# A change to a kernel

A Trainium2 kernel in raw Bass. Each change is traced through the code before it is run; then its result is given, and at the end why.

## The inputs

From the reference program:

~~~python
kernel_name = 'mk_flamingo_gated_d2_seqx_r4_fdd3f1'
~~~

The reference program's inputs, by name, type and shape:

~~~text
x: float32 [32, 128, 256]
ctx_1024: float32 [32, 128, 256]
mask_BxS2_ik0: int32 [32, 128]
g_xattn: float32 [2]
g_ffn: float32 [2]
L0_xattn_Wq: float32 [256, 256]
L0_xattn_bq: float32 [256]
L0_xattn_Wk: float32 [256, 256]
L0_xattn_bk: float32 [256]
L0_xattn_Wv: float32 [256, 256]
L0_xattn_bv: float32 [256]
L0_xattn_Wo: float32 [256, 256]
L0_xattn_bo: float32 [256]
L0_ffn_Wr: float32 [256, 8]
L0_ffn_br: float32 [8]
L0_ffn_W_up: float32 [4, 256, 682]
L0_ffn_b_up: float32 [4, 682]
L0_ffn_W_down: float32 [8, 682, 256]
L0_ffn_b_down: float32 [8, 256]
L1_xattn_w_sim: float32 [768]
L1_xattn_b_sim: float32 [1]
L1_xattn_W_qv: float32 [1024, 256]
L1_xattn_b_qv: float32 [256]
L1_ffn_wg: float32 [256, 8]
L1_ffn_W: float32 [8, 256, 256]
L1_ffn_b: float32 [8, 256]
~~~

## The kernel

This version passes the check below. Parts that the changes do not touch are left out, as marked.

~~~python
import numpy as np
import concourse.bass as bass
from concourse import mybir
from contextlib import ExitStack
F32 = mybir.dt.float32
BF16 = mybir.dt.bfloat16
I32 = mybir.dt.int32
ALU = mybir.AluOpType
ACT = mybir.ActivationFunctionType
AX = mybir.AxisListType
REDUCE_MAX = bass.bass_isa.ReduceOp.max
P = 128
BATCHES, SEQ, D = 32, 128, 256
TOKENS = BATCHES * SEQ
QUAD = 4
QT = QUAD * P
QUADS = TOKENS // QT
HALVES = D // P
# ... lines 19 to 24 left out
class Semaphores:
# ... lines 26 to 29 left out
    def new(self, name):
        self.made.append(self.nc.alloc_semaphore(name))
# ... lines 32 to 39 left out
def setup(nc, S, T):
    with ExitStack() as ctx:
        sem = ctx.enter_context(Semaphores(nc)).new
        mask_i = ctx.enter_context(nc.sbuf_tensor("mask_i", [BATCHES, SEQ], I32))
        mask_add = ctx.enter_context(nc.sbuf_tensor("mask_add", [BATCHES, SEQ], BF16))
        ones_row = ctx.enter_context(nc.sbuf_tensor("ones_row", [BATCHES, SEQ], BF16))
        gates = ctx.enter_context(nc.sbuf_tensor("gates", [P, 4], F32))
        loaded, made, masked, stored, tanhed = (sem(n) for n in
            ("su_loaded", "su_made", "su_masked", "su_stored", "su_tanhed"))
# ... lines 49 to 79 left out
def project_qkv(nc, S, T):
    with ExitStack() as ctx:
        sb = lambda n, s, d=F32: ctx.enter_context(nc.sbuf_tensor(n, s, d))
        sem = ctx.enter_context(Semaphores(nc)).new
        ident = S["ident"]
# ... lines 85 to 92 left out
        vareps = sb("vareps", [P, QUAD])
        rstd = sb("rstd", [P, QUAD])
# ... lines 95 to 98 left out
        banks = [ctx.enter_context(nc.psum_tensor(f"pa{i}", [P, 512], F32)) for i in range(8)]
        ps_x, ps_c, ps_q, ps_k = banks[0:2], banks[2:4], banks[4:6], banks[6:8]
# ... lines 101 to 104 left out
        stats_s, moments_s, rstd_s, xn_s = (sem(n) for n in ("pa_stats", "pa_moments", "pa_rstd", "pa_xn"))
# ... lines 106 to 155 left out
            def statistics(q, par, n16):
                dve.wait_ge(x_in_s[par], n16)
                for t in range(QUAD):
                    nc.vector.bn_stats(stats[:, t, :], x_in[par][:, t, :]).then_inc(stats_s, 1)
                settle(nc, S, dve, stats_s, q * QUAD + QUAD)
                for t in range(QUAD):
                    ins = nc.vector.bn_aggr(moments[:, t, :], stats[:, t, :])
                ins.then_inc(moments_s, 1)
# ... lines 164 to 277 left out
TILES = TOKENS // P
# ... lines 279 to 304 left out
def attention(nc, S, T):
    ROWS, SHIFTED, HALF = 3 * HD + 1, 3 * HD + 3, 64
    PAIRS = HEADS // 2
    with ExitStack() as ctx:
        sb = lambda n, s, d=F32: ctx.enter_context(nc.sbuf_tensor(n, s, d))
        sem = ctx.enter_context(Semaphores(nc)).new
        ident, ident_b = S["ident"], S["ident_b"]
# ... lines 312 to 331 left out
        vareps, rstd = sb("b_vareps", [P, 1]), sb("b_rstd", [P, 1])
        xnT = sb("b_xnT", [P, HALVES, P])
        ps = [ctx.enter_context(nc.psum_tensor(f"pb{i}", [P, 512], F32)) for i in range(8)]
        ps_s, ps_st, ps_ctx, ps_ctxT = ps[0:2], ps[2:4], ps[4], ps[5]
        ps_aT, ps_nmT = ps[6][:, 0:D], ps[6][0:2 * HEADS, D:D + P // 2].bitcast(BF16)
        ps_o, ps_xnT = ps[7][:, 0:D], ps[7][:, D:2 * D]
        ps_lg, ps_key = ps_ctxT[:, 0:EXPERTS], ps_ctxT[:, 0:2 * BATCHES]
        w_s, thbo_s, wide_s, ones_s, mask_s, chain, key_ps, key_s = (sem("pb_" + n) for n in (
            "w", "thbo", "wide", "ones", "mask", "chain", "key_ps", "key"))
# ... lines 341 to 362 left out
        def _(sp):
            def load_stacks(q):
# ... lines 365 to 367 left out
                for half in range(2):
                    at = half * HALF
# ... lines 370 to 393 left out
            ones = T["ones_row"][0:PAIRS * QT].rearrange("(a h t) -> a h t", a=1, h=PAIRS)
# ... lines 395 to 431 left out
        def _(pool):
            G = nc.gpsimd
# ... lines 434 to 455 left out
            G.tensor_scalar(bo[:], bo[:], S["tanh_g"][:, 0:1], None, ALU.mult).then_inc(thbo_s, 1)
# ... lines 457 to 477 left out
        def _(dve):
# ... lines 479 to 491 left out
            def row_max(t, u):
                dve.wait_ge(s_ps, 2 * t + u + 1)
                if t >= 1 and u == 0:
                    dve.wait_ge(nm_s, t)
                for b in range(2):
                    h = b * PAIRS + 4 * u
                    V.tensor_reduce(neg_max[:, h:h + 4], ps_s[b][:].rearrange("p (h k) -> p h k", h=4),
                                    AX.X, ALU.max, negate=True).then_inc(max_s, 1)
# ... lines 500 to 510 left out
            def residual(t):
                dve.wait_ge(o_ps, t + 1)
                dve.wait_ge(xb_s, t + 1)
                if t >= 4:
                    dve.wait_ge(x1_out[t // 2 % 2], 16 * (t // 4))
                    dve.wait_ge(xn_s, t - 3)
                V.scalar_tensor_tensor(x1[t // 2 % 2][:, t % 2, :], ps_o, S["tanh_g"][:, 0:1], x_res[t // QUAD % 2][:, t % QUAD, :],
                                       ALU.mult, ALU.add).then_inc(x1_s, 1)
            def statistics(t):
                dve.wait_ge(x1_s, t + 1)
                V.bn_stats(stats[:], x1[t // 2 % 2][:, t % 2, :]).then_inc(stats_s, 1)
                settle(nc, S, dve, stats_s, t + 1)
                if t >= 2:
                    dve.wait_ge(ve_s, t - 1)
                V.bn_aggr(moments[t % 2][:], stats[:]).then_inc(mom_s, 1)
# ... lines 526 to 534 left out
                V.tensor_tensor(S["logits"][:, t, :], ps_lg, br[:], ALU.add).then_inc(lg_s, 1)
# ... lines 536 to 552 left out
        def _(act):
            A = nc.scalar
# ... lines 555 to 561 left out
            for s in range(0, END):
# ... lines 563 to 570 left out
                if is_tile(s):
                    for u in range(2):
# ... lines 573 to 575 left out
                        for b in range(2):
                            A.activation(probs[2 * u + b][:], ps_st[b][:].rearrange("p (h q) -> p h q", h=4), ACT.Exp,
                                         bias=key_cols[:, 1, s:s + 1], scale=key_cols[:, 0, s:s + 1]).then_inc(exp_s, 1)
# ... lines 579 to 591 left out
        def _(pe):
            M = nc.tensor
# ... lines 594 to 705 left out
def route_top_k(nc, S, T):
    E, TT, N = EXPERTS, TOK_T, EXPERTS * TOK_T
    with ExitStack() as ctx:
        sb = lambda n, s, d=F32: ctx.enter_context(nc.sbuf_tensor(n, s, d))
        sem = ctx.enter_context(Semaphores(nc)).new
# ... lines 711 to 741 left out
        ps = [ctx.enter_context(nc.psum_tensor(f"pc{i}", [P, 512], F32)) for i in range(5)]
        ps_k, ps_n, ps_t, ps_c, ps_i = ps
# ... lines 744 to 799 left out
        def _(dve):
# ... lines 801 to 823 left out
            with dve.Fori(0, ROUNDS // UNROLL) as r:
                for u in range(UNROLL):
# ... lines 826 to 830 left out
                    for c in range(3):
                        V.tensor_scalar(junk[:, c, :], keys[:], cand[:, c:c + 1].bitcast(F32), None, ALU.is_ge, ALU.add,
                                        accum_out=count_f[:, c:c + 1]).then_inc(cnt_s, 1)
# ... lines 834 to 836 left out
                    V.tensor_scalar(reached[:], ps_n[:, 0:3], CAP - 0.5, None, ALU.is_ge, ALU.add,
                                    accum_out=n_reached[:]).then_inc(reach_s, 1)
# ... lines 839 to 911 left out
            nc.tensor.transpose(ps_t[:, 0:E], thr_row[:], S["ident"][0:E, 0:E]).then_inc(thrT_s, 1)
# ... lines 913 to 934 left out
def expert_choice_ffn(nc, S, T):
# ... lines 936 to 938 left out
    ST = CAP // P
    with ExitStack() as ctx:
        sb = lambda n, s, d=F32: ctx.enter_context(nc.sbuf_tensor(n, s, d))
        sem = ctx.enter_context(Semaphores(nc)).new
        ident = S["ident"]
        rows = [sb(f"rows{i}", [P, ST, ROW0]) for i in range(2)]
# ... lines 945 to 951 left out
        banks = [ctx.enter_context(nc.psum_tensor(f"pd{i}", [P, 512], F32)) for i in range(8)]
# ... lines 953 to 958 left out
        one_s, t_ps, gT_s, gate_s, u_ps, mid_s, y_ps, y_s, b_in = (sem("pd_" + n) for n in (
# ... lines 960 to 967 left out
        def _(sp):
            sp.wait_ge(one_s, 2)
            def emit(g, first, last):
# ... lines 971 to 975 left out
                sp.dma_start(b_up[:, 0:MT - 1], T["b_up"][bass.ds(g, 1), 0:(MT - 1) * P].rearrange("a (m p) -> p (a m)", p=P),
                             allow_slow_non_contiguous=True).then_inc(b_in, 16)
                sp.dma_start(b_up[0:LAST, MT - 1:MT], T["b_up"][bass.ds(g, 1), (MT - 1) * P:].rearrange("a p -> p a"),
                             allow_slow_non_contiguous=True).then_inc(b_in, 16)
# ... lines 980 to 1045 left out
        def _(act):
            act.wait_ge(one_s, 2)
            def emit(g, first, last):
                for par in range(2):
# ... lines 1050 to 1055 left out
                    for m in range(MT):
# ... lines 1057 to 1060 left out
                        nc.scalar.activation(mid[par][m][0:n, :], ps_u[(par * MT + m) % 4][0:n, :], ACT.Silu,
                                             bias=b_up[0:n, m:m + 1]).then_inc(mid_s, 1)
# ... lines 1063 to 1108 left out
def deep_steps(engine, emit, head, tail):
    for k in range(-head, 8):
        emit(Step(0, k))
    with engine.Fori(2, TILES // 4 - 1) as base:
        for k in range(4):
            emit(Step(base, k))
    for k in range(4 + tail):
# ... lines 1116 to 1130 stand in the diff
        c_in = [sb(f"dc_in{i}", [P, QUAD, D]) for i in range(3)]
        stats, stats4 = sb("d_stats", [P, QUAD, 6]), sb("d_stats4", [P, QUAD, 6])
# ... lines 1133 to 1138 stand in the diff
        encT = two("encT", [P, HALVES, QT])
        encW, cT = sb("encW", [P, HALVES, QT]), sb("d_cT", [P, HALVES, QT])
        neg_max, row_sum, inv = two("d_neg_max", [P, QUAD]), two("d_row_sum", [P, QUAD]), sb("d_inv", [P, QUAD])
        a_w, a_n, aT = two("a_w", [P, QUAD, P]), sb("a_n", [P, QUAD, P]), sb("d_aT", [P, QUAD, P])
        v = sb("d_v", [P, QUAD])
        v_top, v_sum, v_inv = sb("d_v_top", [QUAD, 1]), sb("d_v_sum", [QUAD, 1]), sb("d_v_inv", [QUAD, 1])
# ... lines 1145 to 1154 stand in the diff
        base_i, base = sb("r_base_i", [P, QUAD, E], I32), sb("r_base", [P, QUAD, E])
# ... lines 1156 to 1176 stand in the diff
        x_t = T["resid"].rearrange("(t p) d -> p t d", p=P)
        c_t = T["ctx"].rearrange("(t p) d -> p t d", p=P)
        out_t = T["out"].rearrange("(t p) d -> p t d", p=P)
        FIRST, LAST = -2, QUADS + 3
        is_quad = lambda q: 0 <= q < QUADS
        tiles_of = lambda q: slice(q * QUAD, (q + 1) * QUAD)
        over_d = lambda m: m.unsqueeze(1).broadcast_to([P, QUAD, D])
        dma16 = lambda q: 16 * (q // 3 + 1)
        @block.sync
        def _(sp):
            def load_x(q):
# ... lines 1188 to 1190 left out
                sp.dma_start(x_in[q % 3][:], x_t[:, tiles_of(q), :]).then_inc(x_in_s[q % 3], 16)
            def load_c(q):
                if q >= 3:
                    sp.wait_ge(hq_ps, q - 2)
                sp.dma_start(c_in[q % 3][:], c_t[:, tiles_of(q), :]).then_inc(c_in_s[q % 3], 16)
            load_x(0)
            load_c(0)
            sp.dma_start(w1_row[:], T["w_sim"][0:D].partition_broadcast(P)).then_inc(w_s, 16)
            sp.dma_start(w_sim[:], T["w_sim"].rearrange("(w h p) -> p w h", p=P, h=HALVES), allow_slow_non_contiguous=True).then_inc(w_s, 16)
            sp.dma_start(b_sim[:], T["b_sim"].partition_broadcast(P)).then_inc(w_s, 16)
            sp.dma_start(b_qv[:], T["b_qv"].partition_broadcast(P)).then_inc(w_s, 16)
# ... lines 1202 to 1208 stand in the diff
                if is_quad(s + 3):
# ... lines 1210 to 1216 stand in the diff
            sp.wait_ge(stored_s, 16 * QUADS)
        @block.gpsimd
        def _(pool):
            G = nc.gpsimd
            G.memset(ones[:], 1.0).then_inc(tab_s, 1)
            G.iota(rev_i[:], [[0, QUAD], [-1, E]], base=E, channel_multiplier=0).then_inc(tab_s, 1)
            G.iota(base_i[:], [[0, QUAD], [CAP, E]], base=-DROPPED, channel_multiplier=0).then_inc(tab_s, 1)
# ... lines 1224 to 1234 stand in the diff
                pool.wait_ge(ve4_s, q + 1)
                G.tensor_tensor(rows[:, tiles_of(q), D + 1], vareps4[:], S["minus_half"][:], ALU.pow).then_inc(rstd4_s, 1)
# ... lines 1237 to 1243 stand in the diff
                if s == -1:
                    pool.wait_ge(w_s, 80)
                    G.tensor_scalar(b_qv[:], b_qv[:], S["tanh_g"][:, 1:2], None, ALU.mult).then_inc(thb_s, 1)
                    pool.wait_ge(thb_s, 1)
# ... lines 1248 to 1254 stand in the diff
                    pool.wait_ge(enc_s, QUAD * (u + 1))
                    if u >= 1:
                        pool.wait_ge(s1_s, QUAD * u)
# ... lines 1258 to 1263 stand in the diff
                    for t in range(u * QUAD, (u + 1) * QUAD):
# ... lines 1265 to 1284 stand in the diff
            def row_max(q):
                dve.wait_ge(sim_ps, q + 1)
                V.tensor_reduce(neg_max[q % 2][:], ps_s[:].rearrange("p (t j) -> p t j", t=QUAD), AX.X, ALU.max, negate=True).then_inc(max_s, 1)
                dve.wait_ge(s1_s, QUAD * (q + 1))
# ... lines 1289 to 1298 stand in the diff
            def weights_of_keys(q):
                dve.wait_ge(exp_s, QUAD * (q + 1))
                V.reciprocal(inv[:], row_sum[q % 2][:]).then_inc(inv_s, 1)
                dve.wait_ge(inv_s, q + 1)
                V.tensor_tensor(a_n[:], a_w[q % 2][:], inv[:].unsqueeze(2).broadcast_to([P, QUAD, P]), ALU.mult).then_inc(an_s, 1)
            def top_of_rows(q):
                dve.wait_ge(vt_ps, q + 1)
                V.tensor_reduce(v_top[:], ps_m[0:QUAD, 0:P], AX.X, ALU.max, negate=True).then_inc(vtop_s, 1)
            def weights_of_rows(q):
                dve.wait_ge(vexp_s, q + 1)
                V.reciprocal(v_inv[:], v_sum[:]).then_inc(vinv_s, 1)
                dve.wait_ge(vinv_s, q + 1)
                V.tensor_scalar(v_row[:], v_exp[:], v_inv[:], None, ALU.mult).then_inc(vrow_s, 1)
# ... lines 1312 to 1326 stand in the diff
                    ins = V.bn_aggr(moments4[q % 2][:, t, :], stats4[:, t, :])
                ins.then_inc(mom4_s, 1)
                dve.wait_ge(mom4_s, q + 1)
                V.tensor_copy(rows[:, tiles_of(q), D], moments4[q % 2][:, :, 0])
            def statistics(q):
                dve.wait_ge(x_in_s[q % 3], dma16(q))
                for t in range(QUAD):
                    V.bn_stats(stats[:, t, :], x_in[q % 3][:, t, :]).then_inc(st_s, 1)
                settle(nc, S, dve, st_s, QUAD * (q + 1))
                for t in range(QUAD):
                    ins = V.bn_aggr(moments[q % 2][:, t, :], stats[:, t, :])
                ins.then_inc(mom_s, 1)
            def shifts(q):
                dve.wait_ge(rstd_s, q + 1)
                dve.wait_ge(mom_s, q + 1)
                V.scalar_tensor_tensor(shift[q % 2][:], moments[q % 2][:, :, 0], -1.0, rstd[q % 2][:], ALU.mult, ALU.mult).then_inc(shift_s, 1)
            def context_columns(q):
                dve.wait_ge(hc_ps, q + 1)
                V.tensor_copy(hc_col[:], ps_m[:, 0:QUAD * HALVES].rearrange("p (t h) -> p t h", h=HALVES)).then_inc(hcol_s, 1)
# ... lines 1346 to 1360 stand in the diff
                link(u, 3, V.tensor_tensor(first[:], first[:], rev[:], ALU.mult))
                link(u, 4, V.tensor_reduce(best[:], first[:], AX.X, ALU.max))
# ... lines 1363 to 1366 left out
                V.tensor_scalar(rows[:, tiles_of(u), D + 2], gate[:], S["tanh_g"][:, 3:4], None, ALU.mult)
            def put(u):
                dve.wait_ge(cnt_ps, u + 1)
                V.tensor_tensor(rank[:], counts(0), seen[:].unsqueeze(1).broadcast_to([P, QUAD, E]), ALU.add).then_inc(counted_s, 1)
                dve.wait_ge(counted_s, 2 * u + 1)
                V.tensor_tensor(seen[:], seen[:], ps_cnt[:, QUAD * E:QUAD * E + E], ALU.add).then_inc(counted_s, 1)
                dve.wait_ge(counted_s, 2 * u + 2)
                V.tensor_tensor(place[:], rank[:], base[:], ALU.add)
                V.scalar_tensor_tensor(flat(kept), flat(rank), CAP - 0.5, flat(chosen), ALU.is_lt, ALU.mult).then_inc(put_chain, 1)
                dve.wait_ge(put_chain, 2 * u + 1)
                V.tensor_tensor(place[:], place[:], kept[:], ALU.mult).then_inc(put_chain, 1)
                dve.wait_ge(put_chain, 2 * u + 2)
                V.tensor_reduce(slot[:], place[:], AX.X, ALU.add).then_inc(slot_s, 1)
                dve.wait_ge(slot_s, u + 1)
                V.tensor_scalar(dest[:, tiles_of(u), 0], slot[:], float(DROPPED), None, ALU.add).then_inc(dest_s, 1)
            dve.wait_ge(tab_s, 4)
            V.tensor_copy(rev[:], rev_i[:])
            V.tensor_copy(base[:], base_i[:])
            V.memset(seen[:], 0.0)
            V.tensor_copy(rows[:, :, D + 3], tok_i[:])
# ... lines 1387 to 1430 stand in the diff
        def _(act):
            A = nc.scalar
            def normalise(q):
                act.wait_ge(shift_s, q + 1)
                act.wait_ge(rstd_s, q + 1)
                if q >= 2:
                    act.wait_ge(hc_ps, q - 1)
                    act.wait_ge(prod_s, q - 1)
# ... lines 1439 to 1444 stand in the diff
                if is_quad(s):
                    act.wait_ge(max_s, s + 1)
                    if s >= 2:
                        act.wait_ge(an_s, s - 1)
# ... lines 1449 to 1460 stand in the diff
                    if u >= 2:
                        act.wait_ge(v_s, u - 1)
                    for t in range(QUAD):
                        A.activation(prod[:, t, :], prod[:, t, :], ACT.Copy, accum_out=s1[u % 2][:, t:t + 1]).then_inc(s1_s, 1)
# ... lines 1465 to 1486 stand in the diff
            def similarity(q):
                pe.wait_ge(encW_s, 2 * q + 2)
# ... lines 1489 to 1491 left out
                for t in range(QUAD):
                    for h in range(HALVES):
# ... lines 1494 to 1531 stand in the diff
            def keys_across(q):
                pe.wait_ge(an_s, q + 1)
                for t in range(QUAD):
                    ins = M.transpose(ps_s[:, t * P:(t + 1) * P], a_n[:, t, :], ident[:])
                ins.then_inc(at_ps, 1)
            def columns_back(q):
                pe.wait_ge(vrow_s, q + 1)
                M.transpose(ps_m[:, 0:QUAD], v_row[:], ident[0:QUAD, 0:QUAD]).then_inc(batt_ps, 1)
            def queries(q):
                pe.wait_ge(aT_s, q + 1)
                pe.wait_ge(cT_s, 2 * q + 2)
                for h in range(HALVES):
                    for t in range(QUAD):
                        ins = M.matmul(ps_hq[h][:, t * P:(t + 1) * P], c_in[q % 3][:, t, h * P:(h + 1) * P], aT[:, t, :], start=True, stop=True)
                ins.then_inc(hq_ps, 1)
            def context(q):
                pe.wait_ge(batt_s, q + 1)
                for t in range(QUAD):
                    for h in range(HALVES):
                        ins = M.matmul(ps_m[:, t * HALVES + h:t * HALVES + h + 1], enc[q % 2][:, t, h * P:(h + 1) * P], batt[:, t:t + 1],
                                       start=True, stop=True)
# ... lines 1553 to 1560 stand in the diff
                ins.then_inc(te_ps, 1)
# ... lines 1562 to 1564 left out
                for h in range(HALVES):
# ... lines 1566 to 1583 stand in the diff
                    for r in range(t):
                        M.matmul(ps_cnt[:, t * E:(t + 1) * E], S["ones_b"][:], chosen[:, r, :], start=False, stop=(r == t - 1))
                for t in range(QUAD):
                    ins = M.matmul(ps_cnt[:, C:C + E], S["ones_b"][:], chosen[:, t, :], start=(t == 0), stop=(t == QUAD - 1))
                ins.then_inc(cnt_ps, 1)
            pe.wait_ge(tab_s, 4)
            pe.wait_ge(w_s, 80)
            for h in range(HALVES):
                ins = M.matmul(ps_m[:, 0:E], ones[:], wg[:, h, :], start=(h == 0), stop=(h == HALVES - 1))
            ins.then_inc(mid_ps, 1)
            for s in range(FIRST, LAST):
# ... lines 1595 to 1604 stand in the diff
                    rows_across(s)
# ... lines 1606 to 1611 left out
                    out(s - 1, 3)
# ... lines 1613 to 1623 stand in the diff
    ST = CAP // P
    with ExitStack() as ctx:
        sb = lambda n, s, d=F32: ctx.enter_context(nc.sbuf_tensor(n, s, d))
        two = lambda n, s, d=F32: [sb(f"{n}{i}", s, d) for i in range(2)]
        sem = ctx.enter_context(Semaphores(nc)).new
        rows, xn = [sb(f"g_rows{i}", [P, ST, ROW1]) for i in range(4)], [sb(f"g_xn{i}", [P, ST, D]) for i in range(3)]
        rT = two("g_rT", [P, HALVES, CAP])
        w, bias = ([sb(f"g_{n}{i}", s) for i in range(4)] for n, s in (("w", [P, HALVES, D]), ("b", [P, D])))
        yb, y, idx = two("g_yb", [P, ST, D]), two("g_y", [P, ST, D]), two("g_idx", [P, ST], I32)
        ps = [ctx.enter_context(nc.psum_tensor(f"pg{i}", [P, 512], F32)) for i in range(8)]
# ... lines 1634 to 1705 left out
                        ins = nc.tensor.transpose(ps[par * 2 + h][:, c * P:(c + 1) * P], xn[e % 3][:, c, h * P:(h + 1) * P], S["ident"][:])
# ... lines 1707 to 1723 left out
def program(nc, T):
    with ExitStack() as ctx:
        def keep(name, shape, dtype=F32):
            return ctx.enter_context(nc.sbuf_tensor("s_" + name, shape, dtype))
        S = {name: keep(name, shape, dtype) for name, shape, dtype in (
            ("ident", [P, P], F32), ("ident_b", [P, P], BF16), ("minus_half", [P, QUAD], F32), ("eps", [P, QUAD], F32), ("spare", [P, 1], F32), ("tanh_g", [P, 4], F32),
            ("zero", [P, ROW1], F32), ("logits", [P, TILES, EXPERTS], F32), ("ones_b", [P, P], BF16), ("before", [P, P], BF16),
            ("keep", [P, EXPERTS, TILES], F32))}
# ... lines 1732 to 1758 left out
    arrays, T = {}, {}
# ... lines 1760 to 1762 left out
        T[name] = nc.dram_tensor("in_" + name, a.shape, mybir.dt.from_np(a.dtype), kind="ExternalInput").ap()
# ... lines 1764 to 1767 left out
        T[name] = nc.dram_tensor("scratch_" + name, shape, dtype, kind="Internal").ap()
# ... lines 1769 to 1772 left out
~~~

## The check

Each version is built for the chip and then run in the instruction-level simulator with its race detector on. The run must end, and the outputs must be finite and agree with the reference within bounds. A version can fail by a data race, a semaphore race, a deadlock, NaN or inf, wrong values, a read of memory that it has not written, or a refusal by the build. The simulator fills memory that was never written with NaN and refuses most reads of bytes that still belong to an earlier tile.

## Change 1, to the kernel above

~~~diff
--- before.py
+++ after.py
@@ -1116,15 +1116,16 @@
         emit(Step(TILES // 4 - 1, k))
 def bidirectional_attention(nc, S, T):
     E = EXPERTS
+    DL, DLL = D + E, D + 2 * E
     with ExitStack() as ctx:
         sb = lambda n, s, d=F32: ctx.enter_context(nc.sbuf_tensor(n, s, d))
         two = lambda n, s, d=F32: [sb(f"{n}{i}", s, d) for i in range(2)]
         sem = ctx.enter_context(Semaphores(nc)).new
         ident = S["ident"]
-        w_f = sb("w_f", [P, 4, HALVES, D])
+        w_f, wT = sb("w_f", [P, 4, HALVES, DL]), sb("d_wT", [P, 4, HALVES, HALVES, P])
         w_sim = sb("w_sim", [P, 3, HALVES])
         w1_row, b_sim = sb("w1_row", [P, D]), sb("b_sim", [P, 1])
-        b_qv = sb("b_qv", [P, D])
+        b_qv, b_col, b_wide, b_lg = sb("b_qv", [P, D]), sb("b_col", [P, HALVES]), sb("b_wide", [P, HALVES, P]), sb("b_lg", [P, E])
         wg, wg_mid = sb("wg", [P, HALVES, E]), sb("wg_mid", [P, HALVES, E])
         ones = sb("d_ones", [P, P])
         x_in = [sb(f"dx_in{i}", [P, QUAD, D]) for i in range(3)]
@@ -1133,6 +1134,7 @@
         moments, moments4 = two("d_moments", [P, QUAD, 2]), two("d_moments4", [P, QUAD, 2])
         vareps, vareps4 = sb("d_vareps", [P, QUAD]), sb("d_vareps4", [P, QUAD])
         rstd, shift = two("d_rstd", [P, QUAD]), two("d_shift", [P, QUAD])
+        dev = sb("d_dev", [P, TILES])
         enc = two("enc", [P, QUAD, D])
         prod = sb("d_prod", [P, QUAD, D])
         s1 = two("d_s1", [P, QUAD])
@@ -1145,10 +1147,11 @@
         v_exp, v_row = sb("d_v_exp", [QUAD, P]), sb("d_v_row", [QUAD, P])
         batt, hc_col = sb("d_batt", [P, QUAD]), sb("d_hc_col", [P, QUAD, HALVES])
         hqT, ehqT = two("hqT", [P, HALVES, QT]), two("ehqT", [P, HALVES, QT])
-        w_c = two("d_w_c", [P, QUAD, HALVES, D])
+        w_c = two("d_w_c", [P, QUAD, HALVES, DLL])
         xb = two("dxb", [P, QUAD, D])
-        x3T = sb("d_x3T", [P, HALVES, QT])
         rows = sb("d_rows", [P, TILES, ROW1])
+        lg_raw = two("r_lg_raw", [P, QUAD, 2 * E])
+        lg_enc, lg_sum, lg_all = (sb(n, [P, QUAD, E]) for n in ("r_lg_enc", "r_lg_sum", "r_lg_all"))
         lgs = sb("r_lgs", [P, QUAD, E])
         prob, first = sb("r_prob", [P, QUAD, E]), sb("r_first", [P, QUAD, E])
         rev_i, rev = sb("r_rev_i", [P, QUAD, E], I32), sb("r_rev", [P, QUAD, E])
@@ -1156,21 +1159,21 @@
         tok_i = sb("r_tok_i", [P, TILES], I32)
         tmax, tsum, gate, best = (sb("r_" + n, [P, QUAD]) for n in ("tmax", "tsum", "gate", "best"))
         chosen = sb("r_chosen", [P, QUAD, E], BF16)
-        seen = sb("r_seen", [P, E])
+        seen, slot = sb("r_seen", [P, E]), sb("r_slot", [P, QUAD])
         rank, kept, place = sb("r_rank", [P, QUAD, E]), sb("r_kept", [P, QUAD, E]), sb("r_place", [P, QUAD, E])
-        slot = sb("r_slot", [P, QUAD])
         dest = sb("r_dest", [P, TILES, 1], I32)
         ps = [ctx.enter_context(nc.psum_tensor(f"pe{i}", [P, 512], F32)) for i in range(8)]
         ps_e, ps_c, ps_s, ps_o, ps_m = ps[0:2], ps[2:4], ps[4], ps[5:7], ps[7]
-        ps_x3, ps_hq, ps_cnt = ps_e, ps_c, ps_o[1]
+        ps_hq, ps_cnt = ps_c, ps_o[1][:, DLL:DLL + QUAD * E + E]
         wf_s, w_s, thb_s, tab_s, mid_ps, mid_s = (sem("pe_" + n) for n in ("wf", "w", "thb", "tab", "mid_ps", "mid"))
+        wT_ps, wT_s, wl_ps, wl_s, wide_s, dev_s = (sem("pe_" + n) for n in ("wT_ps", "wT", "wl_ps", "wl", "wide", "dev"))
         x_in_s, c_in_s = [sem(f"pe_xin{i}") for i in range(3)], [sem(f"pe_cin{i}") for i in range(3)]
         (st_s, mom_s, ve_s, rstd_s, shift_s, enc_s, prod_s, s1_s, te_ps, tc_ps, encT_s, cT_s, encW_s, sim_ps, max_s, exp_s, inv_s,
          an_s, at_ps, aT_s, v_s, vt_ps, vtop_s, vexp_s, vinv_s, vrow_s, batt_ps, batt_s, hc_ps, hcol_s, wc_s, hq_ps, hqT_s, ehqT_s,
-         xb_s, out_ps, x3_s, st4_s, mom4_s, ve4_s, rstd4_s, x3_ps, x3T_s, lg_ps, lgs_s, stored_s) = (sem("pe_" + n) for n in (
+         xb_s, out_ps, x3_s, st4_s, mom4_s, ve4_s, rstd4_s, lgr_s, lge_s, lgs_s, stored_s) = (sem("pe_" + n) for n in (
             "st", "mom", "ve", "rstd", "shift", "enc", "prod", "s1", "te_ps", "tc_ps", "encT", "cT", "encW", "sim_ps", "max", "exp",
             "inv", "an", "at_ps", "aT", "v", "vt_ps", "vtop", "vexp", "vinv", "vrow", "batt_ps", "batt", "hc_ps", "hcol", "wc", "hq_ps",
-            "hqT", "ehqT", "xb", "out_ps", "x3", "st4", "mom4", "ve4", "rstd4", "x3_ps", "x3T", "lg_ps", "lgs", "stored"))
+            "hqT", "ehqT", "xb", "out_ps", "x3", "st4", "mom4", "ve4", "rstd4", "lgr", "lge", "lgs", "stored"))
         sub_s, pexp_s, chosen_s, cnt_ps, counted_s, slot_s, dest_s, sent_s, chain, put_chain = (sem("pr_" + n) for n in (
             "sub", "exp", "chosen", "cnt_ps", "counted", "slot", "dest", "sent", "chain", "put_chain"))
         block = ctx.enter_context(nc.Block())
@@ -1202,7 +1205,9 @@
             sp.dma_start(wg[:], T["wg"].rearrange("(h p) n -> p h n", p=P)).then_inc(w_s, 16)
             load_x(1)
             load_c(1)
-            sp.dma_start(w_f[:], T["W_qv"].rearrange("(b h p) n -> p b h n", p=P, h=HALVES)).then_inc(wf_s, 16)
+            sp.dma_start(b_col[:], T["b_qv"].rearrange("(h p) -> p h", p=P), allow_slow_non_contiguous=True).then_inc(wf_s, 16)
+            for b in range(4):
+                sp.dma_start(w_f[:, b, :, 0:D], T["W_qv"][b * D:(b + 1) * D, :].rearrange("(h p) n -> p h n", p=P)).then_inc(wf_s, 16)
             load_x(2)
             load_c(2)
             for s in range(QUADS + 1):
@@ -1210,7 +1215,7 @@
                     load_x(s + 3)
                 u = s - 1
                 if is_quad(u):
-                    sp.wait_ge(x3_s, 2 * u + 2)
+                    sp.wait_ge(x3_s, QUAD * (u + 1))
                     sp.dma_start(out_t[:, tiles_of(u), :], rows[:, tiles_of(u), 0:D]).then_inc(stored_s, 16)
                 if is_quad(s + 3):
                     load_c(s + 3)
@@ -1224,11 +1229,15 @@
             G.iota(tok_i[:], [[-P, TILES]], base=TOKENS, channel_multiplier=-1).then_inc(tab_s, 1)
             def inverse_deviation(q):
                 pool.wait_ge(mom_s, q + 1)
+                if q >= 1:
+                    pool.wait_ge(dev_s, q)
                 G.tensor_tensor(vareps[:], moments[q % 2][:, :, 1], S["eps"][:], ALU.add).then_inc(ve_s, 1)
                 pool.wait_ge(ve_s, q + 1)
                 if q >= 2:
                     pool.wait_ge(enc_s, QUAD * (q - 1))
                 G.tensor_tensor(rstd[q % 2][:], vareps[:], S["minus_half"][:], ALU.pow).then_inc(rstd_s, 1)
+                pool.wait_ge(rstd_s, q + 1)
+                G.tensor_tensor(dev[:, tiles_of(q)], vareps[:], rstd[q % 2][:], ALU.mult).then_inc(dev_s, 1)
             def inverse_deviation4(q):
                 pool.wait_ge(mom4_s, q + 1)
                 G.tensor_tensor(vareps4[:], moments4[q % 2][:, :, 1], S["eps"][:], ALU.add).then_inc(ve4_s, 1)
@@ -1237,7 +1246,7 @@
             def elementwise(q, j):
                 pool.wait_ge(hqT_s, 2 * q + 2)
                 if q >= 2:
-                    pool.wait_ge(out_ps, 2 * (q - 2) + 2)
+                    pool.wait_ge(out_ps, QUAD * (q - 1))
                 cols = slice(j * 2 * P, (j + 1) * 2 * P)
                 G.tensor_tensor(ehqT[q % 2][:, :, cols], hqT[q % 2][:, :, cols], encT[q % 2][:, :, cols], ALU.mult).then_inc(ehqT_s, 1)
             for s in range(FIRST, LAST):
@@ -1248,7 +1257,7 @@
                 if is_quad(s):
                     pool.wait_ge(x_in_s[s % 3], dma16(s))
                     if s >= 2:
-                        pool.wait_ge(x3_s, 2 * (s - 2) + 2)
+                        pool.wait_ge(x3_s, QUAD * (s - 1))
                     G.tensor_tensor(xb[s % 2][:], x_in[s % 3][:], over_d(b_qv[:]), ALU.add).then_inc(xb_s, 1)
                 u = s + 1
                 if is_quad(u):
@@ -1258,6 +1267,12 @@
                     G.tensor_tensor(prod[:], enc[u % 2][:], over_d(w1_row[:]), ALU.mult).then_inc(prod_s, 1)
                 if is_quad(s + 2):
                     inverse_deviation(s + 2)
+                if is_quad(s):
+                    elementwise(s, 0)
+                if is_quad(s - 1):
+                    inverse_deviation4(s - 1)
+                if is_quad(s):
+                    elementwise(s, 1)
                 u = s - 3
                 if is_quad(u):
                     pool.wait_ge(dest_s, u + 1)
@@ -1265,20 +1280,14 @@
                         pool.indirect_dma_start(out=T["slots"], out_offset=bass.IndirectOffsetOnAxis(ap=dest[:, t, :], axis=0),
                                                 in_=rows[:, t, :], in_offset=None,
                                                 bounds_check=TOKENS - 1, oob_is_err=False).then_inc(sent_s, 16)
-                if is_quad(s):
-                    elementwise(s, 0)
-                if is_quad(s - 1):
-                    inverse_deviation4(s - 1)
-                if is_quad(s):
-                    elementwise(s, 1)
             pool.wait_ge(sent_s, 16 * TILES)
         @block.vector
         def _(dve):
             V = nc.vector
             LINKS = 6
+            counts = lambda i: ps_cnt[:, i * QUAD * E:(i + 1) * QUAD * E].rearrange("p (t e) -> p t e", e=E)
             over_e = lambda m: m[:].unsqueeze(2).broadcast_to([P, QUAD, E])
             flat = lambda m: m[:].rearrange("p t e -> p (t e)")
-            counts = lambda i: ps_cnt[:, i * QUAD * E:(i + 1) * QUAD * E].rearrange("p (t e) -> p t e", e=E)
             def link(u, i, ins):
                 ins.then_inc(chain, 1)
                 dve.wait_ge(chain, u * LINKS + i)
@@ -1289,10 +1298,17 @@
                 dve.wait_ge(max_s, q + 1)
                 V.scalar_tensor_tensor(v[:], s1[q % 2][:], b_sim[:], neg_max[q % 2][:], ALU.add, ALU.subtract).then_inc(v_s, 1)
             def scaled_logits(u):
-                dve.wait_ge(lg_ps, u + 1)
+                raw = lg_raw[u % 2]
+                dve.wait_ge(lgr_s, QUAD * (u + 1))
+                dve.wait_ge(dev_s, u + 1)
+                V.tensor_tensor(lg_enc[:], raw[:, :, E:2 * E], dev[:, tiles_of(u)].unsqueeze(2).broadcast_to([P, QUAD, E]), ALU.mult).then_inc(lge_s, 1)
+                dve.wait_ge(lge_s, 3 * u + 1)
+                V.scalar_tensor_tensor(lg_sum[:], raw[:, :, 0:E], S["tanh_g"][:, 1:2], lg_enc[:], ALU.mult, ALU.add).then_inc(lge_s, 1)
+                dve.wait_ge(lge_s, 3 * u + 2)
+                V.tensor_tensor(lg_all[:], lg_sum[:], b_lg[:].unsqueeze(1).broadcast_to([P, QUAD, E]), ALU.add).then_inc(lge_s, 1)
+                dve.wait_ge(lge_s, 3 * u + 3)
                 dve.wait_ge(rstd4_s, u + 1)
-                V.tensor_tensor(lgs[:], ps_m[:, 0:QUAD * E].rearrange("p (t e) -> p t e", e=E),
-                                rows[:, tiles_of(u), D + 1].unsqueeze(2).broadcast_to([P, QUAD, E]), ALU.mult).then_inc(lgs_s, 1)
+                V.tensor_tensor(lgs[:], lg_all[:], rows[:, tiles_of(u), D + 1].unsqueeze(2).broadcast_to([P, QUAD, E]), ALU.mult).then_inc(lgs_s, 1)
                 dve.wait_ge(lgs_s, u + 1)
                 link(u, 1, V.tensor_reduce(tmax[:], lgs[:], AX.X, ALU.max))
                 V.tensor_tensor(prob[:], lgs[:], over_e(tmax), ALU.subtract).then_inc(sub_s, 1)
@@ -1312,15 +1328,22 @@
             def column_weights(q):
                 dve.wait_ge(batt_ps, q + 1)
                 V.tensor_copy(batt[:], ps_m[:, 0:QUAD]).then_inc(batt_s, 1)
-            def residual(q, j):
-                dve.wait_ge(out_ps, 2 * q + j + 1)
+            def residual(q, t):
+                n = q * QUAD + t
+                dve.wait_ge(out_ps, n + 1)
                 dve.wait_ge(xb_s, q + 1)
-                pair = slice(q * QUAD + 2 * j, q * QUAD + 2 * j + 2)
-                V.scalar_tensor_tensor(rows[:, pair, 0:D], ps_o[j][:].rearrange("p (t d) -> p t d", d=D), S["tanh_g"][:, 1:2],
-                                       xb[q % 2][:, 2 * j:2 * j + 2, :], ALU.mult, ALU.add).then_inc(x3_s, 1)
-                dve.wait_ge(x3_s, 2 * q + j + 1)
-                for t in (2 * j, 2 * j + 1):
-                    V.bn_stats(stats4[:, t, :], rows[:, q * QUAD + t, 0:D]).then_inc(st4_s, 1)
+                V.scalar_tensor_tensor(rows[:, n, 0:D], ps_o[t % 2][:, 0:D], S["tanh_g"][:, 1:2], xb[q % 2][:, t, :],
+                                       ALU.mult, ALU.add).then_inc(x3_s, 1)
+                dve.wait_ge(x3_s, n + 1)
+                V.bn_stats(stats4[:, t, :], rows[:, n, 0:D]).then_inc(st4_s, 1)
+            def logit_columns():
+                dve.wait_ge(wl_ps, 1)
+                V.tensor_copy(w_f[:, :, :, D:DL], ps_o[0][:, 0:8 * E].rearrange("p (b h e) -> p b h e", b=4, h=HALVES)).then_inc(wl_s, 1)
+                V.tensor_copy(b_lg[:], ps_o[0][:, 8 * E:9 * E]).then_inc(wl_s, 1)
+                for i in range(2):
+                    for t in range(QUAD):
+                        V.tensor_copy(w_c[i][:, t, :, DL:DLL], wg_mid[:]).then_inc(wl_s, 1)
+                dve.wait_ge(wl_s, 2 + 2 * QUAD)
             def moments_of_result(q):
                 settle(nc, S, dve, st4_s, QUAD * (q + 1))
                 for t in range(QUAD):
@@ -1346,15 +1369,10 @@
                 dve.wait_ge(hcol_s, q + 1)
             def fold(q, t):
                 if q >= 2:
-                    dve.wait_ge(out_ps, 2 * (q - 2) + 2)
-                for h in range(HALVES):
-                    V.scalar_tensor_tensor(w_c[q % 2][:, t, h, :], w_f[:, 3, h, :], hc_col[:, t, h:h + 1], w_f[:, 0, h, :],
+                    dve.wait_ge(out_ps, QUAD * (q - 1))
+                for h in range(HALVES):
+                    V.scalar_tensor_tensor(w_c[q % 2][:, t, h, 0:DL], w_f[:, 3, h, :], hc_col[:, t, h:h + 1], w_f[:, 0, h, :],
                                            ALU.mult, ALU.add).then_inc(wc_s, 1)
-            def weigh(q):
-                for h in range(HALVES):
-                    dve.wait_ge(encT_s, 2 * q + h + 1)
-                    V.tensor_scalar(encW[:, h, :], encT[q % 2][:, h, :], w_sim[:, 2, h:h + 1], w_sim[:, 1, h:h + 1],
-                                    ALU.mult, ALU.add).then_inc(encW_s, 1)
             def choose(u):
                 V.tensor_tensor(first[:], lgs[:], over_e(tmax), ALU.is_equal).then_inc(chain, 1)
                 dve.wait_ge(chain, u * LINKS + 2)
@@ -1387,44 +1405,50 @@
             for s in range(FIRST, LAST):
                 if is_quad(s):
                     row_max(s)
-                if is_quad(s - 2):
-                    scaled_logits(s - 2)
+                if is_quad(s - 1):
+                    fold(s - 1, 2)
+                    fold(s - 1, 3)
                 if is_quad(s):
                     weights_of_keys(s)
-                if is_quad(s):
                     top_of_rows(s)
-                if is_quad(s - 3):
-                    put(s - 3)
+                if is_quad(s - 1):
+                    residual(s - 1, 0)
                 if is_quad(s):
                     weights_of_rows(s)
                 if is_quad(s - 1):
-                    residual(s - 1, 0)
+                    residual(s - 1, 1)
+                if is_quad(s - 2):
+                    scaled_logits(s - 2)
+                if is_quad(s - 1):
+                    residual(s - 1, 2)
+                if is_quad(s - 3):
+                    put(s - 3)
+                if is_quad(s - 1):
+                    residual(s - 1, 3)
                 if is_quad(s - 2):
                     choose(s - 2)
-                if is_quad(s + 2):
-                    statistics(s + 2)
                 if s == -2:
                     dve.wait_ge(w_s, 80)
                     dve.wait_ge(mid_ps, 1)
                     for h in range(HALVES):
                         V.scalar_tensor_tensor(wg_mid[:, h, :], ps_m[:, 0:E], -1.0 / D, wg[:, h, :], ALU.mult, ALU.add).then_inc(mid_s, 1)
-                if is_quad(s - 1):
-                    residual(s - 1, 1)
                 if is_quad(s):
                     column_weights(s)
                 if is_quad(s - 1):
                     moments_of_result(s - 1)
+                if is_quad(s + 2):
+                    statistics(s + 2)
+                if s == -1:
+                    dve.wait_ge(wf_s, 80)
+                    dve.wait_ge(tab_s, 4)
+                    for h in range(HALVES):
+                        V.tensor_scalar(b_wide[:, h, :], ones[:], b_col[:, h:h + 1], S["tanh_g"][:, 1:2], ALU.mult, ALU.mult).then_inc(wide_s, 1)
                 if s == 0:
-                    dve.wait_ge(wf_s, 16)
+                    logit_columns()
                 if is_quad(s):
                     context_columns(s)
                     fold(s, 0)
                     fold(s, 1)
-                if is_quad(s + 1):
-                    weigh(s + 1)
-                if is_quad(s):
-                    fold(s, 2)
-                    fold(s, 3)
                 if is_quad(s + 2):
                     shifts(s + 2)
         @block.scalar
@@ -1439,6 +1463,14 @@
                 for t in range(QUAD):
                     A.activation(enc[q % 2][:, t, :], x_in[q % 3][:, t, :], ACT.Identity, bias=shift[q % 2][:, t:t + 1],
                                  scale=rstd[q % 2][:, t:t + 1]).then_inc(enc_s, 1)
+            def turned_weights(b):
+                act.wait_ge(wT_ps, b + 1)
+                A.activation(wT[:, b].rearrange("p h n d -> p (h n d)"), ps_o[b % 2][:], ACT.Copy).then_inc(wT_s, 1)
+            def raw_logits(q, t):
+                act.wait_ge(x3_s, q * QUAD + t + 1)
+                if q >= 2:
+                    act.wait_ge(lge_s, 3 * (q - 2) + 2)
+                A.activation(lg_raw[q % 2][:, t, :], ps_o[t % 2][:, D:DLL], ACT.Copy).then_inc(lgr_s, 1)
             for s in range(FIRST, LAST):
                 if is_quad(s + 1):
                     normalise(s + 1)
@@ -1449,12 +1481,18 @@
                     for t in range(QUAD):
                         A.activation(a_w[s % 2][:, t, :], ps_s[:, t * P:(t + 1) * P], ACT.Exp, bias=neg_max[s % 2][:, t:t + 1],
                                      accum_out=row_sum[s % 2][:, t:t + 1]).then_inc(exp_s, 1)
+                if s == 0:
+                    turned_weights(0)
+                    turned_weights(1)
+                if is_quad(s):
+                    act.wait_ge(vtop_s, s + 1)
+                    A.activation(v_exp[:], ps_m[0:QUAD, 0:P], ACT.Exp, bias=v_top[:], accum_out=v_sum[:]).then_inc(vexp_s, 1)
+                if is_quad(s - 1):
+                    raw_logits(s - 1, 0)
+                    raw_logits(s - 1, 1)
                 if is_quad(s - 2):
                     act.wait_ge(sub_s, s - 1)
                     A.activation(prob[:], prob[:], ACT.Exp).then_inc(pexp_s, 1)
-                if is_quad(s):
-                    act.wait_ge(vtop_s, s + 1)
-                    A.activation(v_exp[:], ps_m[0:QUAD, 0:P], ACT.Exp, bias=v_top[:], accum_out=v_sum[:]).then_inc(vexp_s, 1)
                 u = s + 1
                 if is_quad(u):
                     act.wait_ge(prod_s, u + 1)
@@ -1465,22 +1503,27 @@
                 if is_quad(s):
                     act.wait_ge(at_ps, s + 1)
                     A.activation(aT[:], ps_s[:].rearrange("p (t j) -> p t j", t=QUAD), ACT.Copy).then_inc(aT_s, 1)
+                if is_quad(s - 1):
+                    raw_logits(s - 1, 2)
+                    raw_logits(s - 1, 3)
+                if is_quad(s):
                     for h in range(HALVES):
                         act.wait_ge(hq_ps, s + 1)
                         A.activation(hqT[s % 2][:, h, :], ps_hq[h][:], ACT.Copy).then_inc(hqT_s, 1)
+                if s == 0:
+                    turned_weights(2)
+                    turned_weights(3)
                 if is_quad(u):
+                    if u == 0:
+                        act.wait_ge(w_s, 80)
                     for h in range(HALVES):
                         act.wait_ge(te_ps, u + 1)
-                        A.activation(encT[u % 2][:, h, :], ps_e[h][:], ACT.Copy).then_inc(encT_s, 1)
+                        A.activation(encW[:, h, :], ps_e[h][:], ACT.Identity, bias=w_sim[:, 1, h:h + 1], scale=w_sim[:, 2, h:h + 1]).then_inc(encW_s, 1)
                     for h in range(HALVES):
                         act.wait_ge(tc_ps, u + 1)
                         A.activation(cT[:, h, :], ps_c[h][:], ACT.Copy).then_inc(cT_s, 1)
-                if is_quad(s - 1):
-                    if s >= 2:
-                        act.wait_ge(lg_ps, s - 1)
                     for h in range(HALVES):
-                        act.wait_ge(x3_ps, s)
-                        A.activation(x3T[:, h, :], ps_x3[h][:], ACT.Copy).then_inc(x3T_s, 1)
+                        A.activation(encT[u % 2][:, h, :], ps_e[h][:], ACT.Copy).then_inc(encT_s, 1)
         @block.tensor
         def _(pe):
             M = nc.tensor
@@ -1494,38 +1537,48 @@
                         ins = M.matmul(ps_s[:, t * P:(t + 1) * P], encW[:, h, t * P:(t + 1) * P], cT[:, h, t * P:(t + 1) * P],
                                        start=(h == 0), stop=(h == HALVES - 1))
                 ins.then_inc(sim_ps, 1)
-            def logits(u):
-                pe.wait_ge(x3T_s, 2 * u + 2)
-                if is_quad(u + 1):
-                    pe.wait_ge(hcol_s, u + 2)
-                for t in range(QUAD):
+            def turn_weights(b):
+                if b >= 2:
+                    pe.wait_ge(wT_s, b - 1)
+                for h in range(HALVES):
+                    for n in range(HALVES):
+                        at = (h * HALVES + n) * P
+                        ins = M.transpose(ps_o[b % 2][:, at:at + P], w_f[:, b, h, n * P:(n + 1) * P], ident[:])
+                ins.then_inc(wT_ps, 1)
+            def logit_weights():
+                pe.wait_ge(wT_s, 4)
+                pe.wait_ge(mid_s, 2)
+                pe.wait_ge(wide_s, 2)
+                for b in range(4):
                     for h in range(HALVES):
-                        ins = M.matmul(ps_m[:, t * E:(t + 1) * E], x3T[:, h, t * P:(t + 1) * P], wg_mid[:, h, :],
-                                       start=(h == 0), stop=(h == HALVES - 1))
-                ins.then_inc(lg_ps, 1)
+                        at = (b * HALVES + h) * E
+                        for n in range(HALVES):
+                            M.matmul(ps_o[0][:, at:at + E], wT[:, b, h, n, :], wg_mid[:, n, :], start=(n == 0), stop=(n == HALVES - 1))
+                for h in range(HALVES):
+                    ins = M.matmul(ps_o[0][:, 8 * E:9 * E], b_wide[:, h, :], wg_mid[:, h, :], start=(h == 0), stop=(h == HALVES - 1))
+                ins.then_inc(wl_ps, 1)
             def out(q, t):
+                n = q * QUAD + t
                 if t % 2 == 0:
                     pe.wait_ge(hqT_s, 2 * q + 2)
                     pe.wait_ge(ehqT_s, 2 * q + t // 2 + 1)
-                    if q >= 1:
-                        pe.wait_ge(x3_s, 2 * (q - 1) + t // 2 + 1)
-                if t == 2 and q >= 2:
+                if n == 0:
+                    pe.wait_ge(wl_s, 1)
+                if n >= 2:
+                    pe.wait_ge(lgr_s, n - 1)
+                if t == 1 and q >= 2:
                     pe.wait_ge(counted_s, 2 * (q - 1))
                 cols = slice(t * P, (t + 1) * P)
-                here = ps_o[t // 2][:, t % 2 * D:(t % 2 + 1) * D]
-                for h in range(HALVES):
-                    M.matmul(here, hqT[q % 2][:, h, cols], w_f[:, 1, h, :], start=(h == 0), stop=False)
-                for h in range(HALVES):
-                    M.matmul(here, ehqT[q % 2][:, h, cols], w_f[:, 2, h, :], start=False, stop=False)
                 pe.wait_ge(wc_s, 2 * QUAD * q + 2 * t + 2)
                 for h in range(HALVES):
-                    ins = M.matmul(here, encT[q % 2][:, h, cols], w_c[q % 2][:, t, h, :], start=False, stop=(h == HALVES - 1))
-                if t % 2:
-                    ins.then_inc(out_ps, 1)
+                    M.matmul(ps_o[t % 2][:, 0:DLL], encT[q % 2][:, h, cols], w_c[q % 2][:, t, h, :], start=(h == 0), stop=False)
+                for h in range(HALVES):
+                    M.matmul(ps_o[t % 2][:, 0:DL], hqT[q % 2][:, h, cols], w_f[:, 1, h, :], start=False, stop=False)
+                for h in range(HALVES):
+                    ins = M.matmul(ps_o[t % 2][:, 0:DL], ehqT[q % 2][:, h, cols], w_f[:, 2, h, :], start=False, stop=(h == HALVES - 1))
+                ins.then_inc(out_ps, 1)
             def rows_across(q):
                 pe.wait_ge(v_s, q + 1)
-                if is_quad(q - 2):
-                    pe.wait_ge(lgs_s, q - 1)
                 if is_quad(q - 1):
                     pe.wait_ge(hcol_s, q)
                 M.transpose(ps_m[0:QUAD, 0:P], v[:], ident[:]).then_inc(vt_ps, 1)
@@ -1553,8 +1606,8 @@
                 ins.then_inc(hc_ps, 1)
             def turn(q):
                 pe.wait_ge(enc_s, QUAD * (q + 1))
-                if q >= 3:
-                    pe.wait_ge(x3T_s, 2 * (q - 3) + 2)
+                if q >= 1:
+                    pe.wait_ge(encT_s, 2 * q)
                 for h in range(HALVES):
                     for t in range(QUAD):
                         ins = M.transpose(ps_e[h][:, t * P:(t + 1) * P], enc[q % 2][:, t, h * P:(h + 1) * P], ident[:])
@@ -1566,18 +1619,10 @@
                     for t in range(QUAD):
                         ins = M.transpose(ps_c[h][:, t * P:(t + 1) * P], c_in[q % 3][:, t, h * P:(h + 1) * P], ident[:])
                 ins.then_inc(tc_ps, 1)
-            def turn_result(q):
-                pe.wait_ge(x3_s, 2 * q + 2)
-                if is_quad(q + 2):
-                    pe.wait_ge(encT_s, 2 * (q + 2) + 2)
-                for h in range(HALVES):
-                    for t in range(QUAD):
-                        ins = M.transpose(ps_x3[h][:, t * P:(t + 1) * P], rows[:, q * QUAD + t, h * P:(h + 1) * P], ident[:])
-                ins.then_inc(x3_ps, 1)
             def count(u):
                 pe.wait_ge(chosen_s, u + 1)
                 if is_quad(u + 1):
-                    pe.wait_ge(x3_s, 2 * (u + 1) + 2)
+                    pe.wait_ge(lgr_s, QUAD * (u + 2))
                 C = QUAD * E
                 for t in range(QUAD):
                     M.matmul(ps_cnt[:, t * E:(t + 1) * E], S["before"][:], chosen[:, t, :], start=True, stop=(t == 0))
@@ -1595,10 +1640,9 @@
                 if is_quad(s):
                     similarity(s)
                 if s == 0:
-                    pe.wait_ge(wf_s, 16)
-                    pe.wait_ge(mid_s, 2)
-                if is_quad(s - 2):
-                    logits(s - 2)
+                    pe.wait_ge(wf_s, 80)
+                    turn_weights(0)
+                    turn_weights(1)
                 if is_quad(s - 1):
                     out(s - 1, 0)
                 if is_quad(s):
@@ -1613,11 +1657,14 @@
                 if is_quad(s):
                     columns_back(s)
                     queries(s)
+                if s == 0:
+                    turn_weights(2)
+                    turn_weights(3)
+                    logit_weights()
+                if is_quad(s):
                     context(s)
                 if is_quad(s + 1):
                     turn(s + 1)
-                if is_quad(s - 1):
-                    turn_result(s - 1)
                 if is_quad(s - 2):
                     count(s - 2)
 def first_choice_ffn(nc, S, T):
~~~

### Trace

1. The diff, hunk by hunk.
- Allocations: `DL = D + E` and `DLL = D + 2 * E`. `w_f` and `w_c` widen. `wT`, `b_col`, `b_wide`, `b_lg`, `dev`, `lg_raw`, `lg_enc`, `lg_sum`, `lg_all` are new, and `x3T` goes.
- PSUM and semaphores: `ps_cnt` becomes columns from `DLL` of `ps_o[1]`, and `ps_x3` goes. New are `wT_ps`, `wT_s`, `wl_ps`, `wl_s`, `wide_s`, `dev_s`, `lgr_s`, `lge_s`.
- SP: `b_col` plus four `w_f` loads; the store waits `x3_s` at 4 per quad.
- Pool: `dev` product, `out_ps` and `x3_s` counts per tile, scatter moved to the end of the trip.
- DVE: new `scaled_logits`, per-tile `residual`, `logit_columns`; `weigh` goes; the loop body is reordered.
- ACT: `turned_weights`, `raw_logits`; `encW` is made here; the `x3T` copies go.
- PE: `turn_weights` and `logit_weights` added, `out` accumulates per tile into `ps_o[t % 2]`, `logits` and `turn_result` go, and waits in `count`, `turn`, `rows_across` change.

2. Space. `E` is set in lines left out. `wT` is 4·2·2·128·4 = 8192 bytes per partition, `b_wide` 1024, and the removed `x3T` returns 4096. The rest scales with `E` and is small. The shown buffers of this stage come to roughly 150 KiB, well under the limit. In PSUM, `ps_cnt` ends at `D + 2E + 4E + E` columns, inside 512 for `E` up to 36.

3. Set-up of the folded weights, s = -1 and s = 0. `wf_s` gets 16 for `b_col` and 4·16 for `w_f`, so 80, matching both `wait_ge(wf_s, 80)`. `turn_weights(0)` and `(1)` fill `ps_o[0]` and `ps_o[1]` (four 128-column transposes, one full bank). `turn_weights(2)` waits `wT_s` 1 and `(3)` waits 2, so each bank is drained first. `logit_weights` waits `wT_s` 4, `mid_s` 2 and `wide_s` 2. DVE issues the `wg_mid` pair at s = -2 and the `b_wide` pair at s = -1, so both counts are reached.

4. Can `out(0, 0)` overwrite `ps_o[0]` while `b_lg` is still being copied, as it waits only `wl_s` 1? It also waits `wc_s` 2. Those folds follow DVE's `dve.wait_ge(wl_s, 2 + 2 * QUAD)`, which is 10: one `w_f` copy, one `b_lg` copy and eight `w_c` copies. Closed by that wait.

5. Accumulation in `out`. The first matmul covers `0:DLL` with `start=(h == 0)`, and every later one covers `0:DLL` or `0:DL` with `start=False`. By the Trainium skill's PSUM page, a first matmul clears the bits of the whole bank on the written quadrants, not the data. The counts in `ps_o[1]` are finished groups by then, so their data survive for `put`; what matters is an unordered access to the bank by another engine. That is what the `counted_s` wait is for.

6. `raw_logits` against `residual`. ACT waits `x3_s` n+1, so DVE's read of tile n in that bank is complete. `out` for n ≥ 2 waits `lgr_s` n-1, which is the read of tile n-2 in the same bank. Sound. `lg_raw[q % 2]` is rewritten after `lge_s` 3(q-2)+2, past both of its reads.

7. Trip s = 1, quad 0. PE issues `out(0, 0)`, then `rows_across(1)`; ACT does `v_exp`, then `raw_logits(0, 0)` and `(0, 1)`. DVE does folds 2 and 3, keys, rows, `residual(0, 0)`, `weights_of_rows(1)`, `residual(0, 1)`, `residual(0, 2)`, `residual(0, 3)`. `out(0, 2)` needs `lgr_s` 1, which `residual(0, 0)` releases. No `counted_s` wait arises, as q = 0. No cycle here.

8. Trip s = 2, quad 1. `scaled_logits(0)` stands after `residual(1, 1)`. The Exp it needs stands on ACT after `raw_logits(1, 1)`, which needs `x3_s` 6 from that residual. This order is consistent. `count(0)` waits `lgr_s` 8, reached after `residual(1, 3)`; `chosen_s` comes from `choose(0)`, after that residual. No `put` runs yet, since s-3 = -1.

9. Trip s = 3, quad 2. Does the bank guard on `ps_o[1]` still fit the new DVE order? PE, in `out(2, 1)`: `if t == 1 and q >= 2: pe.wait_ge(counted_s, 2 * (q - 1))`, so `counted_s` must be 2. The increments of `counted_s` printed are the two in `put(u)`, whose own waits are 2u+1 and 2u+2. So `put(0)` takes it from 0 to 2, and nothing earlier can.

10. Where is `put(0)` at s = 3? The new DVE order is `residual(s - 1, 0)`, `weights_of_rows(s)`, `residual(s - 1, 1)`, `scaled_logits(s - 2)`, `residual(s - 1, 2)`, then `put(s - 3)`. So `put(0)` comes after `residual(2, 1)`.

11. What does `residual(2, 1)` wait for? n = 2·4+1 = 9, so `dve.wait_ge(out_ps, n + 1)` asks for 10. Each `out` adds one: quads 0 and 1 give 8 and `out(2, 0)` gives 9. The tenth is `out(2, 1)` itself, held at `counted_s` 2. DVE stands at `out_ps` 10, PE at `counted_s` 2, and neither can advance.

12. Could a left-out line break the cycle? The call of `out(s - 1, 1)` lies in lines left out of PE's trip, but its position does not matter: wherever it is issued it waits `counted_s` 2. DVE executes its queue in order, so `put(0)` cannot pass the blocked wait. The old code held only the second bank's tiles (t = 2 and 3) on `counted_s`, and ran `put` before either residual. The diff moves the guard to tile 1 but places `put` between residuals 2 and 3.

13. Remaining places. `count(u)` waits `lgr_s` 4(u+2), covering both readers of `ps_o[1]` for quad u+1. `inverse_deviation` rewrites `vareps` only after `dev_s` q. `encW` is rewritten after `te_ps` of a transpose issued behind `similarity` on PE, whose matmuls complete in order. `encT` is copied last, and `turn(q)` waits `encT_s` 2q, past both reads of `ps_e`. No fault found there.

14. Weighing. The set-up and quads 0 and 1 appear sound. At s = 3 the wait cycle between DVE's `residual(2, 1)` and PE's `out(2, 1)` closes on every schedule. No earlier race was found. The forecast is a hang.

Verdict before the run: it deadlocks (chance of passing: 3 in 100).

### Result

The version deadlocked.

~~~text
DeadlockException: Deadlock detected!
simulate(): machine quiescent with 5 timeline(s) still parked — deadlock:
  Core 0: DVE waits for PE, PE waits for DVE.
  The program has branches, so an instruction said to be still to come may never run.
  Core 0: DVE is stuck at I-8334 (EventSemaphore, just before kernel.py:1335): pe_out_ps (Sem153) is 9 and must be >= 10. PE I-9748 (Matmult, kernel.py:1578) would add 1, but comes 6 instructions after I-9742, where PE is stuck; 22 more instructions would add to it.
  Core 0: PE is stuck at I-9742 (EventSemaphore, just before kernel.py:1574): pr_counted (Sem167) is 0 and must be >= 2. DVE I-8358 (TensorTensor, kernel.py:1388) would add 1, but comes 14 instructions after I-8334, where DVE is stuck; 15 more instructions would add to it.
  Core 0: ACT is stuck at I-9155 (EventSemaphore, just before kernel.py:1473): pe_x3 (Sem154) is 9 and must be >= 10. DVE I-8335 (TensorScalarPtr, kernel.py:1335) would add 1, but comes 1 instruction after I-8334, where DVE is stuck; 22 more instructions would add to it.
  Core 0: PL is stuck at I-7842 (EventSemaphore, just before kernel.py:1234): pe_mom (Sem119) is 5 and must be >= 6. DVE I-8408 (BNStatsAggregate, kernel.py:1360) would add 1, but comes 46 instructions after I-8334, where DVE is stuck; 2 more instructions would add to it.
  Core 0: SP is stuck at I-7730 (DMACopy, kernel.py:1219): pe_x3 (Sem154) is 9 and must be >= 12. DVE I-8335 (TensorScalarPtr, kernel.py:1335) would add 1, but comes 1 instruction after I-8334, where DVE is stuck; 22 more instructions would add to it.
~~~

## Trying a fix

Steps 9 to 11 found this fault: DVE at `pe_out_ps` 9 of 10 is `residual(2, 1)`, PE at `pr_counted` 0 of 2 is `out(2, 1)`. `put` must precede `residual(s - 1, 1)`; loosening the guard instead would expose the counts' bank.

~~~diff
--- before.py
+++ after.py
@@ -1416,4 +1416,6 @@
                 if is_quad(s):
                     weights_of_rows(s)
+                if is_quad(s - 3):
+                    put(s - 3)
                 if is_quad(s - 1):
                     residual(s - 1, 1)
@@ -1422,6 +1424,4 @@
                 if is_quad(s - 1):
                     residual(s - 1, 2)
-                if is_quad(s - 3):
-                    put(s - 3)
                 if is_quad(s - 1):
                     residual(s - 1, 3)
~~~

At s = 3 `put(0)` waits only for `cnt_ps` 1, which PE gives at the end of trip 2, so `counted_s` reaches 2 before DVE needs `out(2, 1)`. `put` still precedes `choose(s - 2)`, which rewrites `chosen`. No count or space changes. The risk is a fault in the steady state or the last trips that the hang hid, such as a race on a left-out wait; a pass is likely. Chance of passing: 85 in 100.

The patched version passed the check.

The run confirms that the hang is gone and that no second fault shows in the check; the patched version was not run on a chip. The patch cures the wait cycle and keeps the bank guard. It gives up the change's place for `put`, between residuals 2 and 3; by the printed waits an earlier place in the trip, such as before `residual(s - 1, 0)`, would break the cycle too. "waits only for `cnt_ps` 1" omits `put`'s waits on its own increments. That `choose` "rewrites `chosen`" rests on left-out lines.

## Why change 1 failed

Each engine meets the waits of its stream in program order, so an increment that releases a guard must not stand behind a wait for the guarded work. Before the change `put` ran ahead of both residuals, and the guard covered the second pair of tiles.

A chip would hang too: the semaphore waits are the program's own, and the Trainium skill's page on debugging hangs lists unsatisfiable waits as a cause.

The trace in hindsight. The forecast was right. Steps 9 to 11 decided it, and they hold. One clause of step 8 is false: `scaled_logits(0)` does not need the Exp on ACT. It ends with the subtraction that increments `sub_s`, and the Exp waits for that; the order on the two engines is consistent all the same, and the forecast does not rest on the clause. A clause of step 2 is false as well: `dev` and `b_col` do not scale with `E`, though both are small. Step 12 met the left-out call of `out(s - 1, 1)` and showed that its position does not matter. Step 8 takes `chosen_s` from `choose(0)`, whose increment stands in left-out lines. The counts in the message settle that the output tiles of quads 0 and 1 were made; the space estimate in step 2 is rough, but the build accepted the kernel. The pass of the patched version agrees with step 13, which found no fault in the remaining places.

To carry over. When a change moves a wait that guards a shared buffer, or the increment that releases it, check that the engine which gives the increment reaches it before any wait of its own on work held behind the guard.
